# Re-timing the side work in the attention pipeline: tensor-engine slots, the rotation of the four work banks, and two vector-engine positions

A Trainium2 kernel in raw Bass, reviewed for correctness before it was run.

## The reference

~~~python
import numpy as np
import jax
import jax.numpy as jnp
def _softmax(x, axis=-1):
    return jax.nn.softmax(x, axis=axis)
def _gelu(x):
    return jax.nn.gelu(x, approximate=True)
def _silu(x):
    return jax.nn.silu(x)
def _sigmoid(x):
    return jax.nn.sigmoid(x)
def _layernorm(x, axis=-1, eps=1e-05):
    m = jnp.mean(x, axis=axis, keepdims=True)
    v = jnp.var(x, axis=axis, keepdims=True)
    return (x - m) / jnp.sqrt(v + eps)
def _scatter_add(tgt, idx, src, axis=0):
    return tgt.at[idx].add(src)
def _segment_sum(src, seg, n):
    return jax.ops.segment_sum(src, seg, n)
kernel_name = 'mk_decoder_postln_d1_seqx_r4_ea8e71'
def setup_inputs(seed: int=0):
    np.random.seed(seed)
    _w = jnp.asarray
    def _rec_inputs():
        import jax
        import jax.numpy as jnp
        _rk = jax.random.key(seed)
        x = 7.22e-05 + 1 * jax.random.normal(jax.random.fold_in(_rk, 1), (32, 256, 256), jnp.float32)
        _lenS = 256 - jax.random.randint(jax.random.fold_in(_rk, 7), (32,), 0, max(1, 256 // 4) + 1, jnp.int32)
        _lenS2 = 256 - jax.random.randint(jax.random.fold_in(_rk, 8), (32,), 0, max(1, 256 // 4) + 1, jnp.int32)
        _ctx_1024P = jax.random.normal(jax.random.fold_in(_rk, 11), (32, 16, 256), jnp.float32)
        _ctx_1024c = jax.random.dirichlet(jax.random.fold_in(_rk, 511), 0.3 * jnp.ones((16,), jnp.float32), (32, 256))
        _ctx_1024t = jnp.einsum('bsk,bkd->bsd', _ctx_1024c, _ctx_1024P)
        _ctx_1024t = _ctx_1024t * jax.lax.rsqrt(jnp.mean(jnp.square(_ctx_1024t)) + 1e-12) * 0.953939
        ctx_1024 = 4.13588e-05 + 0.999923 * (_ctx_1024t + 0.3 * jax.random.normal(jax.random.fold_in(_rk, 611), (32, 256, 256), jnp.float32))
        _validS = jnp.arange(256)[None, :] < _lenS[:, None]
        _validS2 = jnp.arange(256)[None, :] < _lenS2[:, None]
        _causal = jnp.tril(jnp.ones((256, 256), dtype=bool))
        mask_Bx1x1xS2_ik0 = jnp.where(jnp.broadcast_to(_validS2[:, None, None, :], (32, 1, 1, 256)), 0, 1).astype(jnp.int32)
        return (x, ctx_1024, mask_Bx1x1xS2_ik0)
    x, ctx_1024, mask_Bx1x1xS2_ik0 = _rec_inputs()
    def _L0_attn_setup():
        import jax, jax.numpy as jnp
        import numpy as np
        HIDDEN = 256
        N_HEAD = 16
        HEAD_DIM = HIDDEN // N_HEAD
        BATCH = 1
        SEQ = 1024
        THETA = 10000.0
        def _rope_cos_sin(seq_len, head_dim, dtype=jnp.float32):
            inv_freq = 1.0 / THETA ** (jnp.arange(0, head_dim, 2, dtype=dtype) / head_dim)
            t = jnp.arange(seq_len, dtype=dtype)
            freqs = jnp.outer(t, inv_freq)
            return (jnp.cos(freqs), jnp.sin(freqs))
        def _apply_rope(x, cos, sin):
            x2 = x.reshape(*x.shape[:-1], -1, 2)
            x_re, x_im = (x2[..., 0], x2[..., 1])
            c = cos[None, :, None, :]
            s = sin[None, :, None, :]
            out_re = x_re * c - x_im * s
            out_im = x_re * s + x_im * c
            out = jnp.stack([out_re, out_im], axis=-1)
            return out.reshape(x.shape)
        key = jax.random.key(seed)
        kx, kq, kk, kv = jax.random.split(key, 4)
        scale = 1.0 / np.sqrt(HIDDEN)
        return {'x': jax.random.normal(kx, (BATCH, SEQ, HIDDEN), dtype=jnp.float32), 'wq': jax.random.normal(kq, (HIDDEN, HIDDEN), dtype=jnp.float32) * scale, 'wk': jax.random.normal(kk, (HIDDEN, HIDDEN), dtype=jnp.float32) * scale, 'wv': jax.random.normal(kv, (HIDDEN, HIDDEN), dtype=jnp.float32) * scale}
    _L0_attn_all = _L0_attn_setup()
    _L0_attn_in = {k: v for k, v in _L0_attn_all.items() if k in ('wq', 'wk', 'wv')}
    del _L0_attn_all
    def _L0_xattn_setup():
        import jax, jax.numpy as jnp
        import numpy as np
        BS, SEQ, D_MODEL, N_HEADS = (4, 512, 256, 16)
        D_HEAD = D_MODEL // N_HEADS
        def _split_heads(x):
            b, s, _ = x.shape
            return x.reshape(b, s, N_HEADS, D_HEAD).transpose(0, 2, 1, 3)
        key = jax.random.key(seed)
        ks = jax.random.split(key, 12)
        s = 1.0 / np.sqrt(D_MODEL)
        return {'Q': jax.random.normal(ks[0], (BS, SEQ, D_MODEL), jnp.float32), 'K': jax.random.normal(ks[1], (BS, SEQ, D_MODEL), jnp.float32), 'V': jax.random.normal(ks[2], (BS, SEQ, D_MODEL), jnp.float32), 'mask': jax.random.randint(ks[3], (BS, 1, 1, SEQ), 0, 2, jnp.int32), 'Wq': jax.random.normal(ks[4], (D_MODEL, D_MODEL), jnp.float32) * s, 'bq': jnp.zeros((D_MODEL,), jnp.float32), 'Wk': jax.random.normal(ks[5], (D_MODEL, D_MODEL), jnp.float32) * s, 'bk': jnp.zeros((D_MODEL,), jnp.float32), 'Wv': jax.random.normal(ks[6], (D_MODEL, D_MODEL), jnp.float32) * s, 'bv': jnp.zeros((D_MODEL,), jnp.float32), 'Wo': jax.random.normal(ks[7], (D_MODEL, D_MODEL), jnp.float32) * s, 'bo': jnp.zeros((D_MODEL,), jnp.float32)}
    _L0_xattn_all = _L0_xattn_setup()
    _L0_xattn_in = {k: v for k, v in _L0_xattn_all.items() if k in ('Wq', 'bq', 'Wk', 'bk', 'Wv', 'bv', 'Wo', 'bo')}
    del _L0_xattn_all
    def _L0_ffn_setup():
        import math
        import jax, jax.numpy as jnp
        import numpy as np
        D_MODEL = 256
        D_HIDDEN = 1024
        N_EXPERTS = 8
        TOP_K = 2
        CAPACITY_FACTOR = 1.25
        key = jax.random.key(seed)
        ks = jax.random.split(key, 8)
        s = 0.02
        x = jax.random.normal(ks[0], (4, 512, D_MODEL), dtype=jnp.float32)
        router_w = jax.random.normal(ks[1], (D_MODEL, N_EXPERTS), dtype=jnp.float32) * s
        router_b = jnp.zeros((N_EXPERTS,), dtype=jnp.float32)
        w1 = jax.random.normal(ks[2], (N_EXPERTS, D_MODEL, D_HIDDEN), dtype=jnp.float32) * s
        b1 = jnp.zeros((N_EXPERTS, D_HIDDEN), dtype=jnp.float32)
        w2 = jax.random.normal(ks[3], (N_EXPERTS, D_HIDDEN, D_MODEL), dtype=jnp.float32) * s
        b2 = jnp.zeros((N_EXPERTS, D_MODEL), dtype=jnp.float32)
        return {'x': x, 'router_w': router_w, 'router_b': router_b, 'w1': w1, 'b1': b1, 'w2': w2, 'b2': b2}
    _L0_ffn_all = _L0_ffn_setup()
    _L0_ffn_in = {k: v for k, v in _L0_ffn_all.items() if k in ('router_w', 'router_b', 'w1', 'b1', 'w2', 'b2')}
    del _L0_ffn_all
    return {'x': x, 'ctx_1024': ctx_1024, 'mask_Bx1x1xS2_ik0': mask_Bx1x1xS2_ik0, 'L0_attn_wq': _L0_attn_in['wq'], 'L0_attn_wk': _L0_attn_in['wk'], 'L0_attn_wv': _L0_attn_in['wv'], 'L0_xattn_Wq': _L0_xattn_in['Wq'], 'L0_xattn_bq': _L0_xattn_in['bq'], 'L0_xattn_Wk': _L0_xattn_in['Wk'], 'L0_xattn_bk': _L0_xattn_in['bk'], 'L0_xattn_Wv': _L0_xattn_in['Wv'], 'L0_xattn_bv': _L0_xattn_in['bv'], 'L0_xattn_Wo': _L0_xattn_in['Wo'], 'L0_xattn_bo': _L0_xattn_in['bo'], 'L0_ffn_router_w': _L0_ffn_in['router_w'], 'L0_ffn_router_b': _L0_ffn_in['router_b'], 'L0_ffn_w1': _L0_ffn_in['w1'], 'L0_ffn_b1': _L0_ffn_in['b1'], 'L0_ffn_w2': _L0_ffn_in['w2'], 'L0_ffn_b2': _L0_ffn_in['b2']}
def reference(x, ctx_1024, mask_Bx1x1xS2_ik0, L0_attn_wq, L0_attn_wk, L0_attn_wv, L0_xattn_Wq, L0_xattn_bq, L0_xattn_Wk, L0_xattn_bk, L0_xattn_Wv, L0_xattn_bv, L0_xattn_Wo, L0_xattn_bo, L0_ffn_router_w, L0_ffn_router_b, L0_ffn_w1, L0_ffn_b1, L0_ffn_w2, L0_ffn_b2):
    import jax
    import jax.numpy as jnp
    def _L0_attn_ref(x, wq, wk, wv):
        import jax, jax.numpy as jnp
        import numpy as np
        HIDDEN = 256
        N_HEAD = 16
        HEAD_DIM = HIDDEN // N_HEAD
        BATCH = 1
        SEQ = 1024
        THETA = 10000.0
        def _rope_cos_sin(seq_len, head_dim, dtype=jnp.float32):
            inv_freq = 1.0 / THETA ** (jnp.arange(0, head_dim, 2, dtype=dtype) / head_dim)
            t = jnp.arange(seq_len, dtype=dtype)
            freqs = jnp.outer(t, inv_freq)
            return (jnp.cos(freqs), jnp.sin(freqs))
        def _apply_rope(x, cos, sin):
            x2 = x.reshape(*x.shape[:-1], -1, 2)
            x_re, x_im = (x2[..., 0], x2[..., 1])
            c = cos[None, :, None, :]
            s = sin[None, :, None, :]
            out_re = x_re * c - x_im * s
            out_im = x_re * s + x_im * c
            out = jnp.stack([out_re, out_im], axis=-1)
            return out.reshape(x.shape)
        B, S, _ = x.shape
        xq = (x @ wq.T).reshape(B, S, N_HEAD, HEAD_DIM).astype(jnp.float32)
        xk = (x @ wk.T).reshape(B, S, N_HEAD, HEAD_DIM).astype(jnp.float32)
        xv = (x @ wv.T).reshape(B, S, N_HEAD, HEAD_DIM).astype(jnp.float32)
        cos, sin = _rope_cos_sin(S, HEAD_DIM)
        q = _apply_rope(xq, cos, sin)
        k = _apply_rope(xk, cos, sin)
        scores = jnp.einsum('bqhd,bkhd->bhqk', q, k) / jnp.sqrt(jnp.asarray(HEAD_DIM, dtype=q.dtype))
        attn = jax.nn.softmax(scores, axis=-1)
        out = jnp.einsum('bhqk,bkhd->bqhd', attn, xv)
        return out.reshape(B, S, N_HEAD * HEAD_DIM)
    def _L0_xattn_ref(Q, K, V, mask, Wq, bq, Wk, bk, Wv, bv, Wo, bo):
        import jax, jax.numpy as jnp
        import numpy as np
        BS, SEQ, D_MODEL, N_HEADS = (4, 512, 256, 16)
        D_HEAD = D_MODEL // N_HEADS
        def _split_heads(x):
            b, s, _ = x.shape
            return x.reshape(b, s, N_HEADS, D_HEAD).transpose(0, 2, 1, 3)
        q = _split_heads(Q @ Wq.T + bq)
        k = _split_heads(K @ Wk.T + bk)
        v = _split_heads(V @ Wv.T + bv)
        scores = jnp.einsum('bhqd,bhkd->bhqk', q, k) / np.sqrt(D_HEAD).astype(np.float32)
        scores = jnp.where(mask == 0, jnp.float32(-1000000000.0), scores)
        attn = jax.nn.softmax(scores, axis=-1)
        ctx = jnp.einsum('bhqk,bhkd->bhqd', attn, v)
        b, h, s, d = ctx.shape
        ctx = ctx.transpose(0, 2, 1, 3).reshape(b, s, h * d)
        return ctx @ Wo.T + bo
    def _L0_ffn_ref(x, router_w, router_b, w1, b1, w2, b2):
        import math
        import jax, jax.numpy as jnp
        import numpy as np
        D_MODEL = 256
        D_HIDDEN = 1024
        N_EXPERTS = 8
        TOP_K = 2
        CAPACITY_FACTOR = 1.25
        B, T, D = x.shape
        N = B * T
        E = N_EXPERTS
        capacity = max(1, math.ceil(N / E * CAPACITY_FACTOR))
        x_flat = x.reshape(N, D)
        logits = x_flat.astype(jnp.float32) @ router_w + router_b
        gates = jax.nn.softmax(logits, axis=-1)
        _, topk_idx = jax.lax.top_k(gates, TOP_K)
        expert_mask = jax.nn.one_hot(topk_idx, E, dtype=jnp.int32).sum(1)
        pos = jnp.cumsum(expert_mask, axis=0) - 1
        expert_mask = expert_mask * (pos < capacity)
        valid = expert_mask > 0
        pos_c = jnp.where(valid, pos, capacity)
        e_idx = jnp.broadcast_to(jnp.arange(E), (N, E))
        dispatched = x_flat[:, None, :] * valid[:, :, None].astype(x.dtype)
        buf = jnp.zeros((E, capacity + 1, D), x.dtype).at[e_idx.ravel(), pos_c.ravel()].add(dispatched.reshape(N * E, D))
        buf = buf[:, :capacity]
        h = jax.nn.gelu(jnp.einsum('ecd,edh->ech', buf, w1) + b1[:, None, :], approximate=False)
        out = jnp.einsum('ech,ehd->ecd', h, w2) + b2[:, None, :]
        pos_g = jnp.minimum(pos_c, capacity - 1)
        gathered = out[e_idx, pos_g]
        weights = (gates * valid).astype(x.dtype)
        y = jnp.einsum('ned,ne->nd', gathered, weights)
        return y.reshape(B, T, D)
    x = _layernorm(x + _L0_attn_ref(x, L0_attn_wq, L0_attn_wk, L0_attn_wv), axis=-1)
    x = _layernorm(x + _L0_xattn_ref(x, ctx_1024, ctx_1024, mask_Bx1x1xS2_ik0, L0_xattn_Wq, L0_xattn_bq, L0_xattn_Wk, L0_xattn_bk, L0_xattn_Wv, L0_xattn_bv, L0_xattn_Wo, L0_xattn_bo), axis=-1)
    x = _layernorm(x + _L0_ffn_ref(x, L0_ffn_router_w, L0_ffn_router_b, L0_ffn_w1, L0_ffn_b1, L0_ffn_w2, L0_ffn_b2), axis=-1)
    return x
_drawn_inputs = setup_inputs
def setup_inputs(seed=0):
    import zlib
    import numpy as np
    out = dict(_drawn_inputs(seed))
    spreads = {'L0_xattn_bq': (0.0, 0.32),
     'L0_xattn_bk': (0.0, 0.8),
     'L0_xattn_bv': (0.0, 0.1),
     'L0_xattn_bo': (0.0, 0.1),
     'L0_ffn_router_b': (0.0, 0.455),
     'L0_ffn_b1': (0.0, 0.8),
     'L0_ffn_b2': (0.0, 0.397)}
    factors = {}
    for name, (base, spread) in spreads.items():
        noise = np.random.default_rng([zlib.crc32(name.encode()), seed]).standard_normal(out[name].shape)
        drawn = base * np.exp(spread * noise) if base else spread * noise
        out[name] = jnp.asarray(drawn.astype(out[name].dtype))
    for name, factor in factors.items():
        out[name] = (out[name] * factor).astype(out[name].dtype)
    return out
~~~

## The kernel before

This version passed the check below.

Parts that the change does not touch are left out, as marked.

~~~python
from contextlib import ExitStack
import numpy as np
import concourse.bass as bass
from concourse import mybir
F32 = mybir.dt.float32
BF16 = mybir.dt.bfloat16
U32 = mybir.dt.uint32
I32 = mybir.dt.int32
ALU = mybir.AluOpType
ACT = mybir.ActivationFunctionType
AX = mybir.AxisListType
P = 128
D = 256
H = 16
R = D // H
S = 256
T2 = S // P
KD = D // P
STRIP = 32
MASK_ROW, MAX_ROW = R, R + 1
SCORE_ROWS, SHIFT_ROWS = R + 1, R + 2
SCALE = 1.0 / 4.0
MASK_VALUE = -1.0e9 / SCALE
EPS = 1e-5
HG = 4
GROUPS_OF_4 = H // HG
DUOS = H // 2
S_BANKS, W_BANKS = 2, 4
SELF, CROSS = 0, 1
Q, K = 0, 1
E = 8
F = 1024
TOP = 2
TILES = 32 * T2
TOKENS = 32 * S
CAP = -(-32 * S * 5 // (E * 4))
ROWS = E * CAP
SKIP = 4 * ROWS
CT = 5
CHUNK = CT * P
CHUNKS = ROWS // CHUNK
HALF = CHUNK // 2
FT = F // P
GT = 8
GROUPS = TILES // GT
SPARE = CAP // P
ROW = D + 2
# ... lines 48 to 59 left out
class Drams:
    def __init__(self):
        self.slots = self.sums = None
    def make(self, nc):
        self.slots = nc.dram_tensor("slot_rows_dram", (ROWS, ROW), F32).ap()
        self.sums = nc.dram_tensor("sums_dram", (TOKENS + SPARE * P, D), F32).ap()
DRAMS = Drams()
# ... lines 67 to 72 left out
def attention(nc, x_rows, x_cols, ctx_cols, mask_cols, w_self, w_cross, biases, tables, router, x2_out,
# ... lines 74 to 76 left out
    with ctx:
        def sb(name, shape, dt=F32):
            return ctx.enter_context(nc.sbuf_tensor(name, shape, dt))
        def steps(name, per):
            return Steps(ctx.enter_context(nc.semaphore(name)), per)
# ... lines 82 to 156 left out
        ps_s = ctx.enter_context(nc.psum_tensor("ps_s", [P, S_BANKS, T2, S], F32))
        ps_e = ctx.enter_context(nc.psum_tensor("ps_e", [P, 2, T2, S], F32))
        ps_w = ctx.enter_context(nc.psum_tensor("ps_w", [P, W_BANKS, 512], F32))
# ... lines 160 to 168 left out
        top = steps("top", 5)
        grew = steps("grew", 1)
        shared = steps("shared", 2)
        chose = steps("chose", 4)
        count_mm = steps("count_mm", 1)
        count_ev = steps("count_ev", 2)
        slotted = steps("slotted", 8)
        owned = steps("owned", 1)
        rows_sent = steps("rows_sent", TOP)
        gone = steps("gone", 16 * TOP * T2)
        slots_zero = ctx.enter_context(nc.semaphore("slots_zero"))
        v_mm = both("v_mm", 1)
        v_ev = both("v_ev", 1)
        qk_mm = both("qk_mm", 2)
        qk_ev = both("qk_ev", 6, 2)
        pad = both("pad", 2, 5)
        tr_mm = both("tr_mm", 4)
        tr_ev = both("tr_ev", 4)
        s_mm = both("s_mm", DUOS)
        s_max = both("s_max", H)
        neg_mm = both("neg_mm", 2)
        neg_ev = both("neg_ev", 2)
        e_mm = both("e_mm", DUOS)
        e_exp = both("e_exp", H)
        pv_mm = both("pv_mm", H // HG)
        pv_ev = both("pv_ev", H // HG)
        o_mm = both("o_mm", 2)
        ln = both("ln", 12, 11)
        ln_r = both("ln_r", 2)
        col_mm = both("col_mm", 1)
        col_ev = both("col_ev", 1)
        proj_mm = steps("proj_mm", 1)
        x1b_made = steps("x1b_made", 1)
        x2T_mm = steps("x2T_mm", 1)
        x2T_ev = steps("x2T_ev", 1)
        r_mm = steps("r_mm", 1)
        r_ev = steps("r_ev", 1)
        fences = {e: ctx.enter_context(nc.semaphore("fence_" + e)) for e in ("pool", "dve")}
        loop_first = 4
        def slots_of(emit, eng):
            def step(i):
                emit(i, SELF, CROSS, i, i - 2)
                emit(i, CROSS, SELF, i - 1, i)
            last_full = NB - 2
            for i in range(loop_first):
                step(i)
            with eng.Fori(loop_first, last_full + 1) as i:
                step(i)
            for i in range(last_full + 1, NB + 3):
                step(i)
        def there(b):
            return not isinstance(b, int) or 0 <= b < NB
        def before(T, b):
            other = b - 2 if T == SELF else b + 1
            return min(other, NB - 1) if isinstance(other, int) else other
        def by_head(a, t):
            return a[:, t, :].rearrange("p (m r) -> p m r", r=R)
        def max_columns(X, p):
            g, j = divmod(p, HG)
            return smax[X][:, :].rearrange("p (f j g t) -> p f j g t", f=2, j=HG, g=2)[:, g // 2, j:j + 2, g % 2, :]
        at = [dict(out_rows=1, x2_columns=5, project=(1, 2, 5, 6), values=(3, 3), columns=4, route=7,
                   stack_k=7, stack_q=7),
              dict(out_rows=1, project=(1, 2, 3, 3), columns=3, values=(4, 5), count=4, project_out=5,
                   stack_k=6, stack_q=7)]
        MAX1, STACK_K1, STACK_Q1, MAX0 = 0, 0, 1, 4
        uses = []
        for X, Y, oX, oY in ((SELF, CROSS, 0, -2), (CROSS, SELF, -1, 0)):
            a = at[X]
            for m in range(DUOS):
                if m == 0:
                    uses.append(("pv", X, 3, oX - 1))
                elif m % 2 == 0:
                    uses.append(("pv", Y, m // 2 - 1, oY))
                if m == a["out_rows"]:
                    uses += [("out_rows", X, 0, oX - 1), ("out_rows", X, 1, oX - 1)]
                if m == MAX1:
                    uses.append(("max_rows", Y, 1, oY))
                if m == STACK_K1:
                    uses.append(("stack_k", X, 1, oX))
                if m == STACK_Q1:
                    uses.append(("stack_q", X, 1, oX))
                if m == a.get("x2_columns"):
                    uses.append(("x2_columns", CROSS, 0, -3))
                for n in (0, 2):
                    if m == a["project"][n]:
                        uses.append(("project", Y, n // 2, oY + 1))
                if m == a["columns"]:
                    uses.append(("columns", X, 0, oX - 1))
                if m == a["values"][0]:
                    uses.append(("values", X, 0, oX))
                if m == a.get("project_out"):
                    uses.append(("project_out", CROSS, 0, oX - 1))
                if m == MAX0:
                    uses.append(("max_rows", X, 0, oX))
                if m == a.get("count"):
                    uses.append(("count", CROSS, 0, -3))
                if m == a["stack_k"]:
                    uses.append(("stack_k", Y, 0, oY + 1))
                if m == a["stack_q"]:
                    uses.append(("stack_q", Y, 0, oY + 1))
                if m == a.get("route"):
                    uses.append(("route", CROSS, 0, -3))
        bank_of = {use[:3]: n % W_BANKS for n, use in enumerate(uses)}
        def bank(name, T, k=0):
            return bank_of[name, T, k]
        def work(name, T, k=0):
            return ps_w[:, bank(name, T, k), :]
        def reader(name, T, b, k=0):
            return {
                "pv": (pv_ev[T], b, k + 1), "out_rows": (ln[T], b, 2 + 2 * k), "values": (v_ev[T], b, 1),
                "columns": (col_ev[T], b, 1), "project_out": (ln[CROSS], b, 5), "x2_columns": (x2T_ev, b, 1),
                "route": (r_ev, b, 1), "count": (count_ev, b, 2),
                "project": (qk_ev[T], b, (k + 1) * qk_ev[T].per // T2), "max_rows": (neg_ev[T], b, k + 1),
                "stack_k": (tr_ev[T], b, 2 * k + 1), "stack_q": (tr_ev[T], b, 2 * k + 2),
            }[name]
        def readers_after(i):
            return {bank(name, T, k): reader(name, T, i + o, k) for name, T, k, o in uses}
        block = ctx.enter_context(nc.Block())
        def load_src(sp, T, b):
            cols = (x_cols, ctx_cols)[T]
            if isinstance(b, int) and b == 0:
                a = cols[0:1]
            else:
                a = cols[bass.ds(b, 1)]
            sp.dma_start(src[T][:, :, :], a.rearrange("b (k p) s -> p (b k) s", p=P)).then_inc(src_in[T].sem, 16)
# ... lines 294 to 364 left out
        def _(pe):
# ... lines 366 to 370 left out
            def take_bank(name, T, b, k=0):
# ... lines 372 to 375 left out
                held[n] = reader(name, T, b, k)
            def values(X, b, t):
                if t == 0:
                    pe.wait_ge(src_in[X].sem, src_in[X].count(b))
                    take_bank("values", X, b)
                for k in range(KD):
                    mm = nc.tensor.matmul(work("values", X)[:, t * D:(t + 1) * D], src[X][:, k, t * P:(t + 1) * P],
                                          wv[X][:, k, :], start=(k == 0), stop=(k == KD - 1))
                if t == T2 - 1:
                    mm.then_inc(v_mm[X].sem, 1)
            def project(Y, b, n):
                half, piece = divmod(n, 2)
                if piece == 0:
                    take_bank("project", Y, b, half)
                if n == 0:
                    pe.wait_ge(src_in[Y].sem, src_in[Y].count(b))
                out = work("project", Y, half)
                if Y == SELF:
                    mm = nc.tensor.matmul(out, src[SELF][:, piece, half * P:(half + 1) * P], wqk[SELF][:, piece, :],
# ... lines 395 to 405 left out
            def make_stack(name, Y, b, half):
                part = K if name == "stack_k" else Q
                if Y == CROSS and part == Q:
                    pe.wait_ge(qk_ev[CROSS].sem, qk_ev[CROSS].count(b))
# ... lines 410 to 462 left out
            def with_values(Y, b, g):
# ... lines 464 to 473 left out
                mm.then_inc(pv_mm[Y].sem, 1)
            def out_rows(X, b, t):
                pe.wait_ge(pv_ev[X].sem, pv_ev[X].count(b))
                take_bank("out_rows", X, b, t)
                for g in range(4):
                    mm = nc.tensor.transpose(work("out_rows", X, t)[:, g * P:(g + 1) * P], outT[X][:, g, t * P:(t + 1) * P], ident[:, :])
                mm.then_inc(o_mm[X].sem, 1)
            def columns(X, b):
                pe.wait_ge(ln[X].sem, ln[X].count(b, 12 if X == SELF else 4))
                take_bank("columns", X, b)
                rows = x1 if X == SELF else att2
                for k in range(KD):
                    for t in range(T2):
                        mm = nc.tensor.transpose(work("columns", X)[:, k * S + t * P:k * S + (t + 1) * P],
                                                 rows[:, t, k * P:(k + 1) * P], ident[:, :])
                mm.then_inc(col_mm[X].sem, 1)
            def project_out(b):
                pe.wait_ge(col_ev[CROSS].sem, col_ev[CROSS].count(b))
                take_bank("project_out", CROSS, b)
                for t in range(T2):
                    for k in range(KD):
                        mm = nc.tensor.matmul(work("project_out", CROSS)[:, t * D:(t + 1) * D],
                                              attT[:, k, t * P:(t + 1) * P], wo[:, k, :],
                                              start=(k == 0), stop=(k == KD - 1))
                mm.then_inc(proj_mm.sem, 1)
            def x2_columns(b):
                pe.wait_ge(ln[CROSS].sem, ln[CROSS].count(b))
                take_bank("x2_columns", CROSS, b)
                for k in range(KD):
                    for t in range(T2):
                        mm = nc.tensor.transpose(work("x2_columns", CROSS)[:, k * S + t * P:k * S + (t + 1) * P],
                                                 x2[:, t, k * P:(k + 1) * P], ident[:, :])
                mm.then_inc(x2T_mm.sem, 1)
            def route(b):
                pe.wait_ge(x2T_ev.sem, x2T_ev.count(b))
                take_bank("route", CROSS, b)
                for t in range(T2):
                    for k in range(KD):
                        mm = nc.tensor.matmul(work("route", CROSS)[:, t * 8:(t + 1) * 8], x2T[:, k, t * P:(t + 1) * P],
                                              rw[:, k, :], start=(k == 0), stop=(k == KD - 1))
                mm.then_inc(r_mm.sem, 1)
# ... lines 515 to 529 left out
            def emit(i, X, Y, bX, bY):
                if X == SELF and (not isinstance(i, int) or loop_first <= i < NB):
                    held.update(readers_after(i - 1))
                a = at[X]
                for m in range(DUOS):
                    duo(X, bX, Y, bY, m)
                    if m == 0 and there(bX - 1):
                        with_values(X, bX - 1, 3)
                    elif m > 0 and m % 2 == 0 and there(bY):
                        with_values(Y, bY, m // 2 - 1)
                    if there(bX - 1) and m == a["out_rows"]:
                        out_rows(X, bX - 1, 0)
                        out_rows(X, bX - 1, 1)
                    if there(bY) and m == MAX1:
                        max_rows(Y, bY, 1)
                    if there(bX) and m == STACK_K1:
                        make_stack("stack_k", X, bX, 1)
                    if there(bX) and m == STACK_Q1:
                        make_stack("stack_q", X, bX, 1)
                    if there(i - 3) and m == a.get("x2_columns"):
                        x2_columns(i - 3)
                    for n in range(4):
                        if there(bY + 1) and m == a["project"][n]:
                            project(Y, bY + 1, n)
                    if there(bX - 1) and m == a["columns"]:
                        columns(X, bX - 1)
                    for t in range(T2):
                        if there(bX) and m == a["values"][t]:
                            values(X, bX, t)
                    if there(bX - 1) and m == a.get("project_out"):
                        project_out(bX - 1)
                    if there(bX) and m == MAX0:
                        max_rows(X, bX, 0)
                    if there(i - 3) and m == a.get("count"):
                        count(i - 3)
                    if there(bY + 1) and m == a["stack_k"]:
                        make_stack("stack_k", Y, bY + 1, 0)
                    if there(bY + 1) and m == a["stack_q"]:
                        make_stack("stack_q", Y, bY + 1, 0)
                    if there(i - 3) and m == a.get("route"):
                        route(i - 3)
            for n in range(4):
                project(SELF, 0, n)
            make_stack("stack_k", SELF, 0, 0)
            make_stack("stack_q", SELF, 0, 0)
            slots_of(emit, pe)
        @block.scalar
        def _(act):
            def stack_columns(name, Y, b, half):
                part = K if name == "stack_k" else Q
                act.wait_ge(tr_mm[Y].sem, tr_mm[Y].count(b, 2 * half + (1 if part == K else 2)))
                if part == K and e_mm[Y].due(b - 1, 4 * half + 4):
# ... lines 582 to 604 left out
            def max_rows(X, b, half):
# ... lines 606 to 608 left out
                nc.scalar.copy(nrows[X][half][:, :], work("max_rows", X, half)[0:H, 0:P]).then_inc(neg_ev[X].sem, 1)
            def columns(X, b):
                act.wait_ge(col_mm[X].sem, col_mm[X].count(b))
                if X == SELF:
# ... lines 613 to 617 left out
                nc.scalar.copy((x1T if X == SELF else attT)[:, :, :],
                               work("columns", X).rearrange("p (k s) -> p k s", k=KD)).then_inc(col_ev[X].sem, 1)
            def x2_columns(b):
                act.wait_ge(x2T_mm.sem, x2T_mm.count(b))
                if r_mm.due(b - 1):
                    act.wait_ge(r_mm.sem, r_mm.count(b - 1))
                nc.scalar.copy(x2T[:, :, :], work("x2_columns", CROSS).rearrange("p (k s) -> p k s", k=KD)).then_inc(x2T_ev.sem, 1)
            def gates(b):
                act.wait_ge(top.sem, top.count(b))
# ... lines 627 to 635 left out
            def emit(i, X, Y, bX, bY):
                a = at[X]
                for m in range(DUOS):
                    if there(bY):
# ... lines 640 to 642 left out
                    elif m > 0 and m % 2 == 0 and there(bY):
                        out_columns(Y, bY, m // 2 - 1)
                    if there(bY) and m == MAX1:
                        max_rows(Y, bY, 1)
                    if there(bX) and m == STACK_K1:
                        stack_columns("stack_k", X, bX, 1)
                    if there(bX) and m == STACK_Q1:
                        stack_columns("stack_q", X, bX, 1)
                    if there(i - 3) and m == a.get("x2_columns"):
                        x2_columns(i - 3)
                    if there(bX - 1) and m == a["columns"]:
                        columns(X, bX - 1)
                    if there(bX) and m == MAX0:
                        max_rows(X, bX, 0)
                    if there(i - 3) and X == SELF and m == 5:
                        rows_to_send(i - 3)
                    if there(i - 3) and X == CROSS and m == 1:
                        gates(i - 3)
                    if there(bY + 1) and m == a["stack_k"]:
                        stack_columns("stack_k", Y, bY + 1, 0)
                    if there(bY + 1) and m == a["stack_q"]:
                        stack_columns("stack_q", Y, bY + 1, 0)
            stack_columns("stack_k", SELF, 0, 0)
            stack_columns("stack_q", SELF, 0, 0)
            slots_of(emit, act)
        @block.vector
        def _(dve):
# ... lines 670 to 691 left out
            def maxima(X, b, p):
# ... lines 693 to 696 left out
                nc.vector.tensor_reduce(max_columns(X, p), ps_s[:, :, :, :], AX.X, ALU.max)\
                  .then_inc(s_max[X].sem, 2)
            def values(X, b):
                dve.wait_ge(v_mm[X].sem, v_mm[X].count(b))
                if pv_mm[X].due(b - 1):
                    dve.wait_ge(pv_mm[X].sem, pv_mm[X].count(b - 1))
                rows = work("values", X).rearrange("p (t h r) -> p t h r", t=T2, h=H)
                if X == SELF:
                    nc.vector.tensor_copy(val[X][:, :, :, 0:R], rows).then_inc(v_ev[X].sem, 1)
# ... lines 706 to 708 left out
            def cross_part(b, half):
                part = (K, Q)[half]
                dve.wait_ge(qk_mm[CROSS].sem, qk_mm[CROSS].count(b, half + 1))
                rows = work("project", CROSS, half).rearrange("p (t h r) -> p t h r", t=T2, h=H)
                bias = bias_qk[:, part * D:(part + 1) * D].rearrange("p (h r) -> p h r", h=H).unsqueeze(1)\
                    .to_broadcast([P, T2, H, R])
# ... lines 715 to 723 left out
            def turn(b, t):
                dve.wait_ge(qk_mm[SELF].sem, qk_mm[SELF].count(b, t + 1))
                if pad[SELF].due(b - 1):
                    dve.wait_ge(pad[SELF].sem, pad[SELF].count(b - 1))
                pairs = work("project", SELF, t).rearrange("p (h c r) -> p h c r", c=2, r=R // 2)
                cos = rope_c[:, t, :].unsqueeze(1).to_broadcast([P, 2 * 2 * H, R // 2])
                sin = rope_s[:, t, :].unsqueeze(1).to_broadcast([P, 2 * H, R // 2])
                nc.vector.tensor_tensor(qk[:, t, :].rearrange("p (m r) -> p m r", r=R // 2),
                                        work("project", SELF, t).rearrange("p (m r) -> p m r", r=R // 2), cos, ALU.mult)\
                  .then_inc(qk_ev[SELF].sem, 1)
                turned = rot[:, t, :].rearrange("p (h c r) -> p h c r", c=2, r=R // 2)
# ... lines 735 to 752 left out
            def divide(X, b, t):
                s, dst = ln[X], (att, att2)[X]
                dve.wait_ge(o_mm[X].sem, o_mm[X].count(b, t + 1))
                heads = work("out_rows", X, t).rearrange("p (h r) -> p h r", h=H)
                if t == 0:
                    if col_mm[X].due(b - 1):
# ... lines 759 to 780 left out
            def second_norm(b):
                dve.wait_ge(proj_mm.sem, proj_mm.count(b))
                dve.wait_ge(x1b_made.sem, x1b_made.count(b))
                nc.vector.tensor_tensor(y2[:, :, :].rearrange("p t d -> p (t d)"), work("project_out", CROSS),
                                        x1b[:, :, :].rearrange("p t d -> p (t d)"), ALU.add).then_inc(ln[CROSS].sem, 1)
                mean_and_variance(CROSS, b, 5, y2, stats2)
# ... lines 787 to 794 left out
            def routing_logits(b):
                dve.wait_ge(r_mm.sem, r_mm.count(b))
                if chose.due(b - 1):
                    dve.wait_ge(chose.sem, chose.count(b - 1))
                nc.vector.tensor_tensor(lg[:, :, :], work("route", CROSS)[:, 0:T2 * E].rearrange("p (t e) -> p t e", e=E),
                                        rb[:, :].unsqueeze(1).to_broadcast([P, T2, E]), ALU.add).then_inc(r_ev.sem, 1)
                dve.wait_ge(r_ev.sem, r_ev.count(b))
# ... lines 802 to 805 left out
                dve.sem_inc(fences["dve"])
                for t in range(T2):
                    nc.vector.max_index(which[:, t, :], best[:, t, :], lg[:, t, :]).then_inc(top.sem, 1)
                nc.vector.tensor_tensor(below[:, :, :], best[:, :, :], best[:, :, 0:1].to_broadcast([P, T2, E]),
                                        ALU.subtract).then_inc(top.sem, 1)
            def shares(b):
                dve.wait_ge(grew.sem, grew.count(b))
                if chose.due(b - 1):
                    dve.wait_ge(chose.sem, chose.count(b - 1))
                nc.vector.tensor_reduce(total[:, :], grown[:, :, :], AX.X, ALU.add).then_inc(shared.sem, 1)
                dve.wait_ge(shared.sem, shared.count(b, 1))
                nc.vector.reciprocal(share[:, :], total[:, :]).then_inc(shared.sem, 1)
            def choose(b):
                dve.wait_ge(shared.sem, shared.count(b))
                if slotted.due(b - 1):
                    dve.wait_ge(slotted.sem, slotted.count(b - 1))
                    dve.wait_ge(count_mm.sem, count_mm.count(b - 1))
                dve.wait_ge(top.sem, top.count(b))
                nc.vector.tensor_tensor(pick[:, :, :, :].rearrange("p c t e -> p t c e"),
                                        expert[:, :].unsqueeze(1).unsqueeze(1).to_broadcast([P, T2, TOP, E]),
                                        which[:, :, 0:TOP].unsqueeze(3).to_broadcast([P, T2, TOP, E]), ALU.is_equal)\
                  .then_inc(chose.sem, 1)
                nc.vector.tensor_tensor(gate[:, :, :], grown[:, :, 0:TOP].rearrange("p t c -> p c t"),
                                        share[:, :].unsqueeze(1).to_broadcast([P, TOP, T2]), ALU.mult)\
                  .then_inc(chose.sem, 1)
                dve.wait_ge(chose.sem, chose.count(b, 1))
                nc.vector.tensor_tensor(chosen[:, :, :], pick[:, 0, :, :], pick[:, 1, :, :], ALU.add)\
                  .then_inc(chose.sem, 1)
                nc.vector.tensor_scalar(base[:, :, :], which[:, :, 0:TOP].rearrange("p t c -> p c t"), float(CAP), None,
                                        ALU.mult).then_inc(chose.sem, 1)
            def positions(b):
                dve.wait_ge(count_mm.sem, count_mm.count(b))
                if slotted.due(b - 1):
                    dve.wait_ge(slotted.sem, slotted.count(b - 1))
                    dve.wait_ge(count_ev.sem, count_ev.count(b - 1))
                ps = work("count", CROSS)
                nc.vector.scalar_tensor_tensor(pos[:, :, :], ps[:, 0:T2 * E].rearrange("p (t e) -> p t e", e=E), -1.0,
                                               carry[:, :].unsqueeze(1).to_broadcast([P, T2, E]), ALU.add, ALU.add)\
                  .then_inc(count_ev.sem, 1)
                dve.wait_ge(count_ev.sem, count_ev.count(b, 1))
                nc.vector.tensor_tensor(carry[:, :], carry[:, :], ps[:, T2 * E:(T2 + 1) * E], ALU.add)\
                  .then_inc(count_ev.sem, 1)
            def own_positions(b):
                dve.wait_ge(slotted.sem, slotted.count(b, 1))
                nc.vector.tensor_reduce(own[:, :, :], at_pos[:, :, :, :], AX.X, ALU.add).then_inc(owned.sem, 1)
            def emit(i, X, Y, bX, bY):
                for p in range(H):
                    if there(bX) and p % 2 == 0:
                        maxima(X, bX, p)
                    if X == SELF:
                        if there(bX - 1) and p in (3, 4):
                            divide(SELF, bX - 1, p - 3)
                        if there(bX - 1) and p == 5:
                            first_norm(bX - 1)
                        if there(bX - 1) and p == 7:
                            first_normed(bX - 1)
                        if there(bY + 1) and p == 6:
                            cross_part(bY + 1, 0)
                        if there(bX) and p == 9:
                            values(SELF, bX)
                        if there(bY + 1) and p == 14:
                            cross_part(bY + 1, 1)
                    else:
                        if there(i - 3) and p == 1:
                            routing_logits(i - 3)
                        if there(bX - 1) and p in (3, 4):
                            divide(CROSS, bX - 1, p - 3)
                        if there(bY + 1) and p == 5:
                            turn(bY + 1, 0)
                        if there(i - 3) and p == 6:
                            shares(i - 3)
                            choose(i - 3)
                        if there(bY + 1) and p == 8:
                            turn(bY + 1, 1)
                        if there(i - 3) and p == 10:
                            positions(i - 3)
                        if there(bX) and p == 11:
                            values(CROSS, bX)
                        if there(bX - 1) and p == 12:
                            second_norm(bX - 1)
                        if there(bX - 1) and p == 14:
                            second_normed(bX - 1)
                        if there(i - 3) and p == 15:
                            own_positions(i - 3)
            turn(0, 0)
            turn(0, 1)
            slots_of(emit, dve)
        @block.gpsimd
        def _(pool):
            def ready():
                pool.sem_inc(fences["pool"])
            def turned_parts(b):
                if tr_mm[SELF].due(b - 1):
                    pool.wait_ge(tr_mm[SELF].sem, tr_mm[SELF].count(b - 1))
                for t in range(T2):
                    pool.wait_ge(qk_ev[SELF].sem, qk_ev[SELF].count(b, 3 * (t + 1)))
                    ready()
                    nc.gpsimd.tensor_tensor(padded[SELF][:, t, :, :, 0:R].rearrange("p c h r -> p (c h) r"),
                                            by_head(qk, t), by_head(rot, t), ALU.add).then_inc(pad[SELF].sem, 1)
            def masked_keys(b):
                s = pad[CROSS]
                if tr_mm[CROSS].due(b - 1):
                    pool.wait_ge(tr_mm[CROSS].sem, tr_mm[CROSS].count(b - 1))
                ready()
                nc.gpsimd.tensor_copy(mask_now[:, :, :], mask_all[:, bass.ds(b, 1), :, :]
                                      .rearrange("p b t m -> p (b t) m")).then_inc(s.sem, 1)
                pool.wait_ge(s.sem, s.count(b, 1))
                ready()
                for t in range(T2):
                    nc.gpsimd.tensor_copy(padded[CROSS][:, t, K, :, MASK_ROW],
                                          mask_now[:, t, 1:2].to_broadcast([P, H])).then_inc(s.sem, 1)
                pool.wait_ge(qk_ev[CROSS].sem, qk_ev[CROSS].count(b, 1))
                ready()
                for t in range(T2):
                    nc.gpsimd.tensor_scalar(padded[CROSS][:, t, K, :, 0:R], by_head(keys, t), mask_now[:, t, 0:1],
                                            None, ALU.mult).then_inc(s.sem, 1)
            def inverse_deviation(X, b):
                pool.wait_ge(ln[X].sem, ln[X].count(b, 10 if X == SELF else 9))
                ready()
                nc.gpsimd.tensor_scalar(veps[X][:, :], mv[X][:, :, 1], EPS, None, ALU.add).then_inc(ln_r[X].sem, 1)
                pool.wait_ge(ln_r[X].sem, ln_r[X].count(b, 1))
                ready()
                nc.gpsimd.tensor_tensor(rstd[X][:, :], veps[X][:, :], minus_half[:, :], ALU.pow).then_inc(ln_r[X].sem, 1)
            def residual_with_bias(b):
                pool.wait_ge(ln[SELF].sem, ln[SELF].count(b))
                if ln[CROSS].due(b - 1, 5):
                    pool.wait_ge(ln[CROSS].sem, ln[CROSS].count(b - 1, 5))
                ready()
                nc.gpsimd.tensor_tensor(x1b[:, :, :], x1[:, :, :], bias_o[:, :].unsqueeze(1).to_broadcast([P, T2, D]),
                                        ALU.add).then_inc(x1b_made.sem, 1)
            def tables_for_routing():
                t = tables_made
                nc.gpsimd.iota(count_i[:, :], [[P, SPARE]], base=TOKENS, channel_multiplier=1).then_inc(t.sem, 1)
                nc.gpsimd.iota(token_i[:, :], [[P, T2]], base=0, channel_multiplier=1)
                nc.gpsimd.iota(expert_i[:, :], [[1, E]], base=0, channel_multiplier=0)
# ... lines 941 to 1040 left out
def experts(nc, slots, results, ident_dram, w1, b1, w2, b2):
    per_expert = CAP // CHUNK
    with ExitStack() as ctx:
        def sb(name, shape, dt=F32):
            return ctx.enter_context(nc.sbuf_tensor(name, shape, dt))
        def sem(name):
            return ctx.enter_context(nc.semaphore(name))
# ... lines 1048 to 1058 left out
        ps_t = ctx.enter_context(nc.psum_tensor("m_ps_t", [P, 2, 512], F32))
        ps_h = ctx.enter_context(nc.psum_tensor("m_ps_h", [P, 4, 512], F32))
        ps_o = ctx.enter_context(nc.psum_tensor("m_ps_o", [P, 2, 512], F32))
# ... lines 1062 to 1185 left out
        def _(dve):
            def columns(q, u):
                for c in range(CT):
                    dve.wait_ge(t_mm.sem, t_mm.count(q, c + 1))
# ... lines 1190 to 1199 left out
            def emit(q, e, u, pe_):
                if not isinstance(q, int) or q + 1 < CHUNKS:
                    columns(q + 1, 1 - u)
                if u == 0:
                    dve.wait_ge(w_in.sems[pe_], w_in.count(e, pe_))
                dve.wait_ge(noted.sem, noted.count(q))
                for c in range(CT):
# ... lines 1207 to 1210 left out
                    nc.vector.tensor_scalar(res[:, u, c, :], res[:, u, c, :], gate_of[:, u, c:c + 1], None, ALU.mult)\
                      .then_inc(o_done.sem, 1)
            columns(0, 0)
            turns(dve, emit)
def combine(nc, x2_dram, results, slot_g, weight, out):
    with ExitStack() as ctx:
        def sb(name, shape, dt=F32):
            return ctx.enter_context(nc.sbuf_tensor(name, shape, dt))
        def sem(name):
            return ctx.enter_context(nc.semaphore(name))
# ... lines 1221 to 1233 left out
        block = ctx.enter_context(nc.Block())
        out_rows = out.rearrange("b s d -> (b s) d")
        @block.sync
        def _(sp):
# ... lines 1238 to 1244 left out
        def _(act):
            def store(q, u):
                act.wait_ge(normed.sem, normed.count(q))
                if sent.due(q - 2):
                    act.wait_ge(sent.sems[u], sent.count(q - 2, u))
                act.dma_start(out_rows[bass.ds(q * (GT * P), GT * P), :].rearrange("(g p) d -> p g d", p=P),
                              done[:, u, :, :]).then_inc(sent.sems[u], 16)
            in_pairs(act, GROUPS, store)
# ... lines 1253 to 1289 left out
def program(nc, a, out):
    NB = 32
    x2_dram = nc.dram_tensor("x2_dram", (NB, S, D), F32).ap()
    slots = nc.dram_tensor("slots_dram", (ROWS, D), F32).ap()
    results = nc.dram_tensor("results_dram", (ROWS, D), F32).ap()
    x2_rows = x2_dram.rearrange("b s d -> (b s) d")
    with ExitStack() as ctx:
        slot_s = ctx.enter_context(nc.sbuf_tensor("slot_s", [P, TOP, TILES], U32))
        slot_g = ctx.enter_context(nc.sbuf_tensor("slot_g", [P, TOP, TILES], U32))
        weight = ctx.enter_context(nc.sbuf_tensor("weight", [P, TOP, TILES], F32))
        logits = ctx.enter_context(nc.sbuf_tensor("logits", [P, NB, T2, E], F32))
# ... lines 1301 to 1309 left out
def kernel(**inputs):
# ... lines 1311 to 1347 left out
    for name, value in arrays.items():
        value = np.ascontiguousarray(value)
        given[f"in_{name}"] = value
        a[name] = nc.dram_tensor(f"in_{name}", value.shape, mybir.dt.from_np(value.dtype), kind="ExternalInput").ap()
    out = nc.dram_tensor("out_0", (32, S, D), F32, kind="ExternalOutput").ap()
# ... lines 1353 to 1356 left out
~~~

## The change

The attention phase runs one layer's score pass beside the other layer's exponent pass in eight duos. Projections, transposes, stacks, maxima, routing and counting are placed between the duos and share four PSUM work banks in rotation. The change gathers this side work into the odd slots 1, 3, 5 and 7, so that the even slots carry only the value products, and makes both pieces of a projection run back to back. `cross_part(bY + 1, 1)` and `positions(i - 3)` move on the vector engine to suit the new places. The bank table `bank_of` is derived from the same placement, so it follows automatically.

~~~diff
--- before.py
+++ after.py
@@ -225,13 +225,13 @@
             return a[:, t, :].rearrange("p (m r) -> p m r", r=R)
         def max_columns(X, p):
             g, j = divmod(p, HG)
             return smax[X][:, :].rearrange("p (f j g t) -> p f j g t", f=2, j=HG, g=2)[:, g // 2, j:j + 2, g % 2, :]
-        at = [dict(out_rows=1, x2_columns=5, project=(1, 2, 5, 6), values=(3, 3), columns=4, route=7,
+        at = [dict(out_rows=1, x2_columns=3, project=(1, 1, 5, 5), values=(3, 3), columns=5, route=7,
                    stack_k=7, stack_q=7),
-              dict(out_rows=1, project=(1, 2, 3, 3), columns=3, values=(4, 5), count=4, project_out=5,
-                   stack_k=6, stack_q=7)]
-        MAX1, STACK_K1, STACK_Q1, MAX0 = 0, 0, 1, 4
+              dict(out_rows=1, project=(1, 1, 3, 3), columns=3, values=(5, 5), count=5, project_out=5,
+                   stack_k=7, stack_q=7)]
+        MAX1, STACK_K1, STACK_Q1, MAX0 = 1, 1, 1, 5
         uses = []
         for X, Y, oX, oY in ((SELF, CROSS, 0, -2), (CROSS, SELF, -1, 0)):
             a = at[X]
             for m in range(DUOS):
@@ -862,9 +862,9 @@
                         if there(bY + 1) and p == 6:
                             cross_part(bY + 1, 0)
                         if there(bX) and p == 9:
                             values(SELF, bX)
-                        if there(bY + 1) and p == 14:
+                        if there(bY + 1) and p == 13:
                             cross_part(bY + 1, 1)
                     else:
                         if there(i - 3) and p == 1:
                             routing_logits(i - 3)
@@ -876,9 +876,9 @@
                             shares(i - 3)
                             choose(i - 3)
                         if there(bY + 1) and p == 8:
                             turn(bY + 1, 1)
-                        if there(i - 3) and p == 10:
+                        if there(i - 3) and p == 12:
                             positions(i - 3)
                         if there(bX) and p == 11:
                             values(CROSS, bX)
                         if there(bX - 1) and p == 12:
~~~

## The check

The check is the build for the chip, then a run in the instruction-level simulator with its race detector on. The run must end, and the outputs must be finite and agree with the reference within bounds. The ways it can end:

A. it passes
B. a data race: two accesses to the same memory (SBUF, PSUM or DRAM) that nothing orders, a PSUM bank conflict among them
C. a semaphore race: a wait that different increments can meet, or an increment or clear that is not ordered with a wait and can change what the wait sees
D. deadlock or hang: instructions wait on each other for ever, whether the build finds the cycle, the simulator stops, or the run times out
E. NaN or inf turns up in an output or on the way
F. wrong values: finite, but they differ from the reference by more than the check allows
G. a read of memory that was never written or still holds another tile's data, or an access out of bounds
H. the build refuses the kernel: no space, an operand or instruction that the hardware rules do not allow, or a check of the builder such as low-precision accumulation
I. the chip stops the program with an error

## The review, before the run

**Bank table.** `uses` follows the order of the tensor engine's `emit`, and each half still has 18 entries. The 36 uses wrap evenly over 4 banks, so `readers_after` stays consistent across the loop edge. Every `take_bank` therefore waits for the reader of the use four places earlier. The new rotation, by bank:

- SELF slot 0: pv S3→0.
- SELF slot 1: out_rows S0→1, out_rows S1→2, max_rows C1→3, stack_k S1→0, stack_q S1→1, project C0→2.
- CROSS slot 0: pv C3→2.
- CROSS slot 1: out_rows C0→3, out_rows C1→0, max_rows S1→1, stack_k C1→2, stack_q C1→3, project S0→0.

Slot 1 now takes six banks out of four. It must wait, inside the slot, for readers of banks that it filled itself.

**Least trusted place: slot 1 against the vector engine's order.** Project C0 takes bank 2 from out_rows S1. Its reader is `"out_rows": (ln[T], b, 2 + 2 * k)`, that is `ln[SELF]` at 4, which `divide(SELF, bX - 1, 1)` supplies.

The vector engine runs that divide at p = 4 (`p in (3, 4)`). At an even p, `maxima(X, bX, p)` comes first. `maxima` at p = 4 reads the two heads of duo 2, so it needs the third `s_mm` of that batch.

The tensor engine issues duo 2 only at m = 2, after every use of slot 1. `ps_s` holds a single duo and `maxima` reads all of it, and the prologue issues no scores, so scores do not appear to run ahead. The body of `duo` is not shown, so this is an inference.

The cycle: the tensor engine in slot 1 waits for `ln[SELF]` 4, the vector engine waits for `s_mm` 3, and that needs the tensor engine past slot 1.

It first closes at i = 1. There bX = 1, so out_rows of batch 0 runs. bY + 1 = 0, so `project(CROSS, 0, 0)` runs too. max_rows C1 is skipped, which changes no bank. The CROSS half has the same cycle: project S0 takes bank 0 from out_rows C1, whose reader is the divide at p = 4.

The old placement avoided this. out_rows S1 sat in bank 0 and was retaken by values S in slot 3. out_rows C1 was retaken by project S1 in slot 3. Both come after duo 2.

stack_q S1 retakes bank 1 from out_rows S0. That divide is at p = 3, behind maxima of duo 1 only, so this is a stall and not a cycle.

**Other places, found safe:**
- pv C1 (slot 4) waits for `cross_part` 0 at p = 6, behind duo 3.
- max_rows S0 (slot 5) retakes the bank of values S, read at p = 9 behind duo 4.
- stack_k C0 (slot 7) waits for `cross_part` 1, now at p = 13 behind duo 6. Its projection ends in slot 5.
- max_rows S1 (CROSS slot 1) waits for `routing_logits` at p = 1.
- `positions` at p = 12 follows count in slot 5, and `own_positions` at p = 15 still comes after it.
- values C at p = 11 and `second_norm` at p = 12 both need slot 5, which is issued before duo 6.
- Stack half 1 in slot 1 and max half 1 in slot 1 both precede duo 4, their first user.
- `tr_mm`, `neg_mm`, `qk_mm` and `o_mm` keep their order and their increments per batch.
- The scalar engine reads the same `at` and constants. Its slot order matches the tensor engine's.
- Shapes, dtypes, operands and arithmetic are unchanged. No new memory is read.

The bank waits keep overwrites ordered, so a race or wrong values is unlikely before the stop. The Trainium skill's page "Debugging Trainium Hangs" lists an unsatisfiable set of semaphore waits as a main cause of a hang, and this has that form. A pass would require `duo` to issue scores one duo ahead.

Chances: A 8%, B 2%, C 1%, D 86%, E 0.5%, F 1%, G 0.5%, H 0.5%, I 0.5%.

Forecast: D.

## The result

The version deadlocked.

~~~text
DeadlockException: Deadlock detected!
simulate(): machine quiescent with 6 timeline(s) still parked — deadlock:
  core 0 I-3007: parked on SemWait { wait: SyncWait { sync_type: semaphore, id: 158, ant_name: Some("col_mm_self"), wait_mode: sem_ge_imm, wait_value: Some(1), wait_reg: None }, receive_overhead_ns: 8 }
  core 0 I-3009: parked on DeviceAcquire { device: Engine { engine: Activation, component: WAIT_STAGE }, role: OTHER, parts: DeviceParts { mask: 65535, mode: 0 } }
  core 0 I-3904: parked on SemWait { wait: SyncWait { sync_type: semaphore, id: 136, ant_name: Some("s_mm_self"), wait_mode: sem_ge_imm, wait_value: Some(11), wait_reg: None }, receive_overhead_ns: 11 }
  core 0 I-4901: parked on SemWait { wait: SyncWait { sync_type: semaphore, id: 154, ant_name: Some("ln_self"), wait_mode: sem_ge_imm, wait_value: Some(10), wait_reg: None }, receive_overhead_ns: 8 }
  core 0 I-562: parked on SemWait { wait: SyncWait { sync_type: semaphore, id: 154, ant_name: Some("ln_self"), wait_mode: sem_ge_imm, wait_value: Some(4), wait_reg: None }, receive_overhead_ns: 12 }
  core 0 I-94: parked on SemWait { wait: SyncWait { sync_type: semaphore, id: 154, ant_name: Some("ln_self"), wait_mode: sem_ge_imm, wait_value: Some(6), wait_reg: None }, receive_overhead_ns: 0 }
  Core 0: PE waits for DVE, DVE waits for PE.
  The program has branches, so an instruction said to be still to come may never run.
  Core 0: PE is stuck at I-562 (EventSemaphore, just before kernel.py:401): ln_self (Sem154) is 2 and must be >= 4. DVE I-3907 (Reciprocal, kernel.py:764) would add 1, but comes 2 instructions after I-3904, where DVE is stuck; 69 more instructions would add to it.
  Core 0: DVE is stuck at I-3904 (EventSemaphore, just before kernel.py:697): s_mm_self (Sem136) is 10 and must be >= 11. PE I-571 (Matmult, kernel.py:449) would add 1, but comes 8 instructions after I-562, where PE is stuck; 37 more instructions would add to it.
  Core 0: ACT is stuck at I-3007 (TensorCopy, kernel.py:618): col_mm_self (Sem158) is 0 and must be >= 1. PE I-605 (Matmult, kernel.py:487) would add 1, but comes 36 instructions after I-562, where PE is stuck; 5 more instructions would add to it.
  Core 0: SP is stuck at I-94 (DMACopy, kernel.py:296): ln_self (Sem154) is 2 and must be >= 6. DVE I-3907 (Reciprocal, kernel.py:764) would add 1, but comes 2 instructions after I-3904, where DVE is stuck; 69 more instructions would add to it.
[cut]
~~~

## The repair

A later version passed the same check. Against the failing version:

~~~diff
--- before.py
+++ after.py
@@ -220,19 +220,19 @@
             return not isinstance(b, int) or 0 <= b < NB
         def before(T, b):
             other = b - 2 if T == SELF else b + 1
             return min(other, NB - 1) if isinstance(other, int) else other
         def by_head(a, t):
             return a[:, t, :].rearrange("p (m r) -> p m r", r=R)
         def max_columns(X, p):
             g, j = divmod(p, HG)
             return smax[X][:, :].rearrange("p (f j g t) -> p f j g t", f=2, j=HG, g=2)[:, g // 2, j:j + 2, g % 2, :]
-        at = [dict(out_rows=1, x2_columns=3, project=(1, 1, 5, 5), values=(3, 3), columns=5, route=7,
+        at = [dict(out_rows=1, x2_columns=3, project=(1, 1, 5, 5), values=(3, 3), columns=4, route=7,
                    stack_k=7, stack_q=7),
               dict(out_rows=1, project=(1, 1, 3, 3), columns=3, values=(5, 5), count=5, project_out=5,
                    stack_k=7, stack_q=7)]
         MAX1, STACK_K1, STACK_Q1, MAX0 = 1, 1, 1, 5
         uses = []
         for X, Y, oX, oY in ((SELF, CROSS, 0, -2), (CROSS, SELF, -1, 0)):
             a = at[X]
             for m in range(DUOS):
                 if m == 0:
@@ -847,35 +847,37 @@
                   .then_inc(count_ev.sem, 1)
             def own_positions(b):
                 dve.wait_ge(slotted.sem, slotted.count(b, 1))
                 nc.vector.tensor_reduce(own[:, :, :], at_pos[:, :, :, :], AX.X, ALU.add).then_inc(owned.sem, 1)
             def emit(i, X, Y, bX, bY):
                 for p in range(H):
                     if there(bX) and p % 2 == 0:
                         maxima(X, bX, p)
                     if X == SELF:
-                        if there(bX - 1) and p in (3, 4):
-                            divide(SELF, bX - 1, p - 3)
+                        if there(bX - 1) and p == 3:
+                            divide(SELF, bX - 1, 0)
+                            divide(SELF, bX - 1, 1)
                         if there(bX - 1) and p == 5:
                             first_norm(bX - 1)
                         if there(bX - 1) and p == 7:
                             first_normed(bX - 1)
                         if there(bY + 1) and p == 6:
                             cross_part(bY + 1, 0)
                         if there(bX) and p == 9:
                             values(SELF, bX)
                         if there(bY + 1) and p == 13:
                             cross_part(bY + 1, 1)
                     else:
                         if there(i - 3) and p == 1:
                             routing_logits(i - 3)
-                        if there(bX - 1) and p in (3, 4):
-                            divide(CROSS, bX - 1, p - 3)
+                        if there(bX - 1) and p == 3:
+                            divide(CROSS, bX - 1, 0)
+                            divide(CROSS, bX - 1, 1)
                         if there(bY + 1) and p == 5:
                             turn(bY + 1, 0)
                         if there(i - 3) and p == 6:
                             shares(i - 3)
                             choose(i - 3)
                         if there(bY + 1) and p == 8:
                             turn(bY + 1, 1)
                         if there(i - 3) and p == 12:
                             positions(i - 3)
~~~

## Which parts matter

Each of these was run through the same check:

- only the part of the repair at lines 229 to 229 (from `at = [dict(out_rows=1, x2_columns=3, project=(1, 1, 5, 5), values=(3, `) of the failing version: deadlocked, as before
- only the part of the repair at lines 856 to 857 (from `if there(bX - 1) and p in (3, 4):`) of the failing version: deadlocked, as before
- only the part of the repair at lines 871 to 872 (from `if there(bX - 1) and p in (3, 4):`) of the failing version: deadlocked, as before
- the repair without its part at lines 229 to 229 (from `at = [dict(out_rows=1, x2_columns=3, project=(1, 1, 5, 5), values=(3, `) of the failing version: deadlocked, as before
- the repair without its part at lines 856 to 857 (from `if there(bX - 1) and p in (3, 4):`) of the failing version: deadlocked, as before
- the repair without its part at lines 871 to 872 (from `if there(bX - 1) and p in (3, 4):`) of the failing version: deadlocked, as before

## Why

**The first cycle, which the tool reports.** Four work banks are shared in rotation, and `take_bank` makes PE wait for the reader of the use four places earlier. The change moves `MAX1` and `STACK_K1` into slot 1. In the SELF half the sequence there is then out_rows S0 → bank 1, out_rows S1 → 2, max_rows C1 → 3, stack_k S1 → 0, stack_q S1 → 1, project C0 → 2. Project C0 therefore retakes the bank of out_rows S1 within the same slot. Before the change, values S in slot 3 retook it.

That reader is `"out_rows": (ln[T], b, 2 + 2 * k)`. For k = 1 and batch 0 it is `ln_self` ≥ 4.

Code order on PE: out_rows S1, then the wait before project C0 (I-562), then duo 2, whose matmul is I-571, 8 instructions later.

Code order on DVE: `divide(SELF, bX - 1, 0)` at p = 3, then `maxima` at p = 4 (its wait is I-3904), then `divide(SELF, bX - 1, 1)`, whose Reciprocal I-3907 is 2 instructions later.

PE at I-562 waits for divide 1, which is behind I-3904. I-3904 waits for duo 2, which is behind I-562.

The numbers place it at i = 1. `s_mm` counts 8 per batch; 10 is batch 0 plus two duos, and 11 is the third duo of batch 1. `ln_self` is 2 because only divide 0 has run. ACT at `col_mm_self` and SP at `ln_self` ≥ 6 wait behind the cycle. So does the waiter for `ln_self` ≥ 10, which fits the Pool's `inverse_deviation`.

**The second cycle.** In the CROSS half, project S0 takes bank 0 from out_rows C1, whose divide also sits at p = 4 behind the maxima of duo 2. Counted out, it first closes at i = 2, where bX − 1 = 0.

**The third cycle.** `columns=5` puts `columns(SELF, bX - 1)` in the same slot as pieces 2 and 3 of `project(CROSS, bY + 1, n)`. In PE's `emit` the project loop stands before `columns`. Both concern batch i − 1.

Half 1 of the CROSS projection is the query (`part = (K, Q)[half]`). In the reference the query comes from the normed rows, and ACT's `columns` copies their transpose into `x1T` after `col_mm`. So PE, at the projection, must wait for a copy of transposes that come later in its own order. The wait itself lies in lines left out, so this step is inferred.

The bank waits around that slot were counted, and none of them closes a cycle.

**The repair.** Both divides now run at p = 3, so the last maxima of their half ahead of them are those of duo 1. Duo 1 opens slot 1, and out_rows S1 or C1 is issued before the projection, so neither of these two things that divide 1 waits behind lies behind that projection. `columns=4` restores the transposes to a slot before the query projection. These edits remove the cycles by changing order; no wait is dropped, so they are cures.

The runs of parts decide how many are needed. Each of the three alone still deadlocks, and the repair without any one still deadlocks. All three are necessary. The rest of the change stays in the passing version: `cross_part` at p = 13, `positions` at p = 12 and the other placements need no repair.

**Not settled.** The tool messages of the partial runs are not shown, so the second and third cycles rest on counting and on the fact of those deadlocks.

## On a chip

The fault would hang a chip too: the waits are semaphore waits in the kernel's own instruction streams, and the signal each side needs stands later in the other's program. This rests on the code and on the Trainium skill's page "Debugging Trainium Hangs", which lists an unsatisfiable set of semaphore waits as a cause of hangs. No run on a chip is shown.

## The review in hindsight

The forecast was right, and so was the place. The deciding step was "Project C0 takes bank 2 from out_rows S1", followed by setting the p = 4 divide behind `maxima` of duo 2. The tool shows the same two engines, `ln_self` 4 and the third `s_mm` of batch 1. The inference that `duo` does not run scores ahead is confirmed by I-571 standing after I-562. The CROSS twin was also named, and the runs of parts agree with it.

One real flaw: the review missed the cycle from `columns=5`. It checked the query projection only as a producer ("Its projection ends in slot 5") and did not ask what that projection reads. A printed fact and an inference from the reference point to it. In `emit` the project loop stands above `columns(X, bX - 1)`, and both now fall in slot 5 for batch i − 1. By the reference, the query half must come from the normed rows, so it presumably reads `x1T`, which ACT fills only after those transposes; the lines that read it are left out. Moving the divides alone would have left the kernel deadlocked.

## What to carry to other kernels

When work is re-timed around a small ring of banks, list the uses in order. For each retake, ask where its reader stands in the other engine's program and what that engine must wait for first; a reader behind a result that the retaking engine issues later is a cycle. When two steps come to share a slot, check which one the code emits first and whether the earlier reads what the later starts. After finding one cycle, keep counting: here three separate edits were each necessary.
